# A change to a kernel

A Trainium2 kernel in raw Bass. Each change is traced through the code before it is run; then its result is given, and at the end why.

## The inputs

The reference program's inputs, by name, type and shape:

~~~text
x: float32 [4, 2048, 512]
ctx_768: float32 [4, 77, 384]
L0_xattn_W_text: float32 [512, 512]
L0_xattn_b_text: float32 [512]
L0_xattn_W_audio: float32 [384, 512]
L0_xattn_b_audio: float32 [512]
L0_xattn_W_out: float32 [512, 512]
L0_xattn_b_out: float32 [512]
L0_xattn_g1: float32 [512]
L0_xattn_beta1: float32 [512]
L0_xattn_g2: float32 [512]
L0_xattn_beta2: float32 [512]
L0_xattn_g_out: float32 [512]
L0_xattn_beta_out: float32 [512]
~~~

## The kernel

This version passes the check below. Parts that the changes do not touch are left out, as marked.

~~~python
from contextlib import ExitStack
import concourse.bass as bass
from concourse import mybir
F32 = mybir.dt.float32
F32R = mybir.dt.float32r
ALU = mybir.AluOpType
ACT = mybir.ActivationFunctionType
AX_X = mybir.AxisListType.X
P = 128
EPS = 1e-5
def cross_attention(nc, x, ctx, w_text, b_text, w_audio, b_audio, w_out, b_out,
                    g1, beta1, g2, beta2, g_out, beta_out, out):
    B, L, D = x.shape
    _, S, DA = ctx.shape
    H = w_text.shape[1]
    KD, KA, KH = D // P, DA // P, H // P
    SCALE = float(H) ** -0.5
    assert D == H == 4 * P and DA % P == 0 and S < P
    T = 2
    ROWS = T * P
    STEPS = B * L // ROWS
    PER_BATCH = L // ROWS
    BS = B * S
    KEYS = [(at, min(P, BS - at)) for at in range(0, BS, P)]
    SW = S + 3
    SC = S + 1
    X_AT, X_ROW = 16, D + 32
    B_AT = 512 - P - SW
    QUAD_AT, QUAD_W = B_AT + SW - 1, D + 2
    LIN_B, SCORE_B, NX_B = SW - 1, 0, S
    LIN_A, SCORE_A, NX_A = 0, 1, S + 1
    WIDTH = [SW + D] + [D - k * P + SW for k in range(1, KD)]
    OFFSET = [sum(WIDTH[:k]) for k in range(KD)]
    Y_AT = [OFFSET[0] + SW] + OFFSET[1:]
    COLS = sum(WIDTH)
    FEAT_AT = [OFFSET[0]] + [OFFSET[k] + D - k * P for k in range(1, KD)]
    SCORE_AT = [FEAT_AT[0] + SCORE_B] + [FEAT_AT[k] + SCORE_A for k in range(1, KD)]
    LIN_AT = [FEAT_AT[0] + LIN_B] + [FEAT_AT[k] + LIN_A for k in range(1, KD)]
    NX_AT = [FEAT_AT[0] + NX_B] + [FEAT_AT[k] + NX_A for k in range(1, KD)]
    with ExitStack() as stack:
        def sb(name, shape, dt=F32):
            return stack.enter_context(nc.sbuf_tensor(name, shape, dt))
        def sem(name):
            return stack.enter_context(nc.semaphore(name))
        psT = stack.enter_context(nc.psum_tensor("psT", [P, 512], F32))
        psY = stack.enter_context(nc.psum_tensor("psY", [P, T, 1024], F32))
        psE = stack.enter_context(nc.psum_tensor("psE", [P, 512], F32))
        psO = stack.enter_context(nc.psum_tensor("psO", [P, 512], F32))
        psD = stack.enter_context(nc.psum_tensor("psD", [P, 512], F32))
        B_BANK = (psY[:, 0, 0:512], psY[:, 1, 0:512])
        A_BANK = (psY[:, 0, 512:1024], psY[:, 1, 512:1024])
        ident = sb("ident", [P, P])
# ... lines 53 to 57 left out
        score_d = psD[:, 0:BS].rearrange("p (b s) -> p b s", b=B)
        floor = psD[:, BS:BS + 2 * T]
        gain = sb("gain", [P, H])
        shift = sb("shift", [P, H])
        neg_half = sb("neg_half", [P, 4])
        xs_rows = sb("xs", [P, B, T, X_ROW])
        xs = xs_rows[:, :, :, X_AT:X_AT + D]
        x_hi = sb("x_hi", [P, 2, T, D], F32R)
        x_lo = sb("x_lo", [P, 2, T, D], F32R)
        sc = sb("sc", [P, B, T, SC])
        sc_part = sb("sc_part", [P, T, SC])
        stat = sb("stat", [P, B, 2 * T])
        stat_eps = sb("stat_eps", [P, B, 2 * T])
        rstd = sb("rstd", [P, B, 2 * T])
        logits = sb("logits", [P, 2, T, S])
        neg_max = sb("neg_max", [P, B, T])
        S_A = P - S
        S_B = S - S_A
        prob = psD[:, BS + 2 * T:BS + 2 * T + T * S].rearrange("p (t s) -> p t s", t=T)
        parts = sb("parts", [P, T, 2 * S], F32R)
        prob_sum = sb("prob_sum", [P, B, T])
        inv_sum = sb("inv_sum", [P, B, T])
        parts_t = sb("parts_t", [P, 2, T, 2, P], F32R)
        hid = sb("hid", [P, 2, T, H])
        shift2 = sb("shift2", [P, B, T])
        zs = sb("zs", [P, B, T, H])
        waste_dve = sb("waste_dve", [P, 4, H + 32], mybir.dt.bfloat16)
        waste_act = sb("waste_act", [P, 2, H], mybir.dt.bfloat16)
        VECS = (g1, g2, beta2, b_audio, beta1, b_text)
# ... lines 87 to 89 left out
        bt_rows = sb("bt_rows", [P, H])
# ... lines 91 to 110 left out
        def borrow(where, n):
            used[where] += n
            assert used[where] <= room[where].shape[1]
            return room[where][:, used[where] - n:used[where]]
# ... lines 115 to 130 left out
        val_a, val_b = wo_hi, wo_lo
# ... lines 132 to 157 left out
        W_BANK = (psT[:], B_BANK[0], psD[:], psO[:])
        V_BANK = (A_BANK[0], A_BANK[1], B_BANK[1], psE[:])
        VAL_BANK = (psT[:], B_BANK[0], A_BANK[1])
        KSQ = (kSq0, A_BANK[1][:, 0:BS], B_BANK[1][:, 0:BS], psE[:, 0:BS])
        M_BANK = (B_BANK[0], A_BANK[0], psO[:], A_BANK[1])
        C_BANK, D_BANK = psE[:], psD[:]
        x_loaded = [[sem(f"x_loaded{b}{t}") for t in range(T)] for b in range(B)]
        out_stored = [sem(f"out_stored{b}") for b in range(B)]
        xT_psum, x_hi_ready, x_lo_ready = sem("xT_psum"), sem("x_hi_ready"), sem("x_lo_ready")
        projB_psum, proj_psum = sem("projB_psum"), sem("proj_psum")
        part_ready, sc_ready, quad_ready = sem("part_ready"), sem("sc_ready"), sem("quad_ready")
        stat_ready = sem("stat_ready")
        rstd_ready = sem("rstd_ready")
        logits_ready = sem("logits_ready")
        max_ready = sem("max_ready")
        prob_ready = sem("prob_ready")
        inv_ready, probT_psum = sem("inv_ready"), sem("probT_psum")
        prob_hi_ready, prob_lo_ready = sem("prob_hi_ready"), sem("prob_lo_ready")
        parts_t_ready = sem("parts_t_ready")
        mix_psum, hid_ready, sq_ready = sem("mix_psum"), sem("hid_ready"), sem("sq_ready")
        shift2_ready = sem("shift2_ready")
        z_ready, zg_ready, out_ready = sem("z_ready"), sem("zg_ready"), sem("out_ready")
        LAST = STEPS - 1
        GAIN_P, SHIFT_P, MIX_P = psT[:], B_BANK[0], A_BANK[1]
        gain_p_ready, shift_p_ready, early_gain, gained_ready, out_tail = sem("gain_p_ready"), sem("shift_p_ready"), sem("early_gain"), sem("gained_ready"), sem("out_tail")
        PLACES = ((True, val_a, 0, 0, S), (True, val_a, S, 0, S_A), (True, val_b, 0, S_A, S), (False, val_b, S_B, 0, S))
        def segments(n):
            at, w = KEYS[n]
            for high, dst, row, first, last in PLACES:
                for q in range(B):
                    lo, hi = max(q * S + first, at), min(q * S + last, at + w)
                    if lo < hi:
                        yield high, dst, q, row + lo - q * S - first, lo - at, hi - lo
        SEGMENTS = sum(1 for n in range(len(KEYS)) for _ in segments(n))
        f32 = lambda ap: ap.bitcast(F32)
        def written_out(body):
            for s in range(1, STEPS + 1):
                body(s % B, s // B, lambda lag, s=s: lag <= s < STEPS + (1 if lag > 0 else 0))
        def pipeline(eng, body, first):
            for b in range(1, B):
                body(b, 0, lambda lag, b=b: b - lag >= 0)
            for k in range(1, first):
                for b in range(B):
                    body(b, k, lambda lag, s=k * B + b: s - lag >= 0)
            with eng.Fori(first, STEPS // B) as i:
                for b in range(B):
                    body(b, i, lambda lag: True)
            body(0, STEPS // B, lambda lag: lag > 0)
        assert T == 2 and B == 4
        def wait_if_positive(eng, s, per, i, const):
            value = per * B * i + const
            if isinstance(i, int) and value <= 0:
                return
            eng.wait_ge(s, value)
        block = stack.enter_context(nc.Block())
        @block.sync
        def _(sp):
# ... lines 215 to 231 left out
            def body(b, i, live):
                if live(0):
                    if isinstance(i, int) and i == 0:
                        if b == 0:
                            sp.wait_ge(wtT_psum, KH)
                            sp.wait_ge(lin_ready, 2)
                        if b == 1:
                            copy_gram(0)
                            sp.wait_ge(lin_ready, KD)
                        if b == 2:
                            for k in range(1, KD):
                                copy_gram(k)
                            sp.wait_ge(wo_ready, KH)
                    for t in range(T):
                        wait_if_positive(sp, hid_ready, T, i, T * (b - B) + t + 1)
                        src = x[b, bass.ds(i * ROWS, ROWS), :].rearrange("(p t) d -> p t d", t=T)[:, t, :]
                        sp.dma_start(xs[:, b, t, :], src).then_inc(x_loaded[b][t], 16)
                if isinstance(i, int) and (i, b) == (0, B - 1):
                    sp.wait_ge(val_psum, len(KEYS))
                    for n in range(len(KEYS)):
                        sp.wait_ge(val_hi_ready, n + 1)
                        sp.wait_ge(val_lo_ready, n + 1)
                        for high, dst, q, row, at, w in segments(n):
                            src = f32(vb_hi) if high else vbuf
                            sp.dma_start(f32(dst[row:row + w, q, :]), src[at:at + w, n, :]).then_inc(val_placed, 16)
                if live(6):
                    q, j = (b - 6) % B, i + (b - 6) // B
                    wait_if_positive(sp, out_ready, T, i, T * (b - 6) + T)
                    dst = out[q, bass.ds(j * ROWS, ROWS), :].rearrange("(p t) d -> p t d", t=T)
                    sp.dma_start(dst, zs[:, q, :, :]).then_inc(out_stored[q], 16)
# ... lines 262 to 265 left out
            with sp.Fori(2, STEPS // B) as i:
                for b in range(B):
                    body(b, i, lambda lag: True)
            for b in range(3):
                body(b, STEPS // B, lambda lag: lag > 3)
            for q, t, done, count in ((LAST - 2, 0, out_ready, T * (LAST - 2) + 1), (LAST - 1, 0, out_tail, 1),
                                      (LAST - 1, 1, out_tail, 2), (LAST, 0, out_tail, 3),
                                      (LAST - 2, 1, out_ready, T * (LAST - 2) + 2), (LAST, 1, out_tail, 4)):
                sp.wait_ge(done, count)
                dst = out[q % B, bass.ds(q // B * ROWS, ROWS), :].rearrange("(p t) d -> p t d", t=T)[:, t, :]
                sp.dma_start(dst, zs[:, q % B, t, :]).then_inc(out_stored[q % B], 16)
            for b in range(B):
                sp.wait_ge(out_stored[b], 16 * (PER_BATCH + (1 if b >= B - 3 else 0)))
        @block.gpsimd
        def _(pool):
            nc.gpsimd.memset(ident[:], 1.0).then_inc(pool_own, 1)
            nc.gpsimd.memset(mean_of, 1.0 / H).then_inc(ones_ready, 1)
            nc.gpsimd.memset(ones, 1.0).then_inc(ones_ready, 1)
# ... lines 284 to 299 left out
            def keys_lo(k):
                pool.wait_ge(vT_ready, k + 1)
                pool.wait_ge(vT_hi_ready, k + 1)
                nc.gpsimd.tensor_tensor(vT_lo[:, k, :], vT[:, k, :], f32(vT_hi[:, k, :]), ALU.subtract).then_inc(vT_lo_ready, 1)
            def out_lo(k):
                pool.wait_ge(wo_hi_ready, k + 1)
                nc.gpsimd.tensor_tensor(wo_lo[:, k, :], wo[:, k, :], f32(wo_hi[:, k, :]), ALU.subtract).then_inc(wo_ready, 1)
# ... lines 307 to 329 left out
            def gain_of(b, i, t, lag):
                q = (b - lag) % B
                wait_if_positive(pool, z_ready, T, i, T * (b - lag) + t + 1)
                nc.gpsimd.tensor_tensor(zs[:, q, t, :], zs[:, q, t, :], gain[:], ALU.mult).then_inc(zg_ready, 1)
            def shift_of(b, i, t, lag):
                q = (b - lag) % B
                wait_if_positive(pool, zg_ready, T, i, T * (b - lag) + t + 1)
                nc.gpsimd.tensor_tensor(zs[:, q, t, :], zs[:, q, t, :], shift[:], ALU.add).then_inc(out_ready, 1)
            def body(b, i, live):
                if live(2) or live(4):
                    wait_if_positive(pool, stat_ready, 1, i, b - 1)
                    nc.gpsimd.tensor_tensor(rstd[:, b, :], stat_eps[:, b, :], neg_half[:], ALU.pow).then_inc(rstd_ready, 1)
                if live(4):
                    q = (b - 4) % B
                    wait_if_positive(pool, rstd_ready, 1, i, b - 1)
                    nc.gpsimd.tensor_tensor(shift2[:, q, :], sc[:, q, :, S], rstd[:, b, T:2 * T], ALU.mult).then_inc(shift2_ready, 1)
                if live(5):
                    gain_of(b, i, 1, 5)
                    shift_of(b, i, 1, 5)
                if isinstance(i, int) and i == STEPS // B:
                    pool.wait_ge(early_gain, 1)
                    nc.gpsimd.tensor_tensor(zs[:, b, 0, :], zs[:, b, 0, :], shift[:], ALU.add).then_inc(out_ready, 1)
                elif live(4):
                    gain_of(b, i, 0, 4)
                    shift_of(b, i, 0, 4)
            written_out(body)
            def root(n, q, at, w):
                pool.wait_ge(stat_ready, n)
                nc.gpsimd.tensor_tensor(rstd[:, q, at:at + w], stat_eps[:, q, at:at + w], neg_half[:, 0:w], ALU.pow).then_inc(rstd_ready, 1)
            def mean_shift(n, j):
                pool.wait_ge(rstd_ready, n)
                nc.gpsimd.tensor_tensor(shift2[:, j % B, :], sc[:, j % B, :, S], rstd[:, j % B, T:2 * T], ALU.mult).then_inc(shift2_ready, 1)
            root(STEPS, (LAST + 2) % B, 0, 2 * T)
            mean_shift(STEPS, LAST - 2)
            def late_gain(j, t):
                pool.wait_ge(z_ready, T * j + t + 1)
                nc.gpsimd.tensor_tensor(zs[:, j % B, t, :], zs[:, j % B, t, :], gain[:], ALU.mult).then_inc(zg_ready, 1)
            def late_shift(j, t):
                pool.wait_ge(zg_ready, T * j + t)
                nc.gpsimd.tensor_tensor(zs[:, j % B, t, :], zs[:, j % B, t, :], shift[:], ALU.add).then_inc(out_ready, 1)
            late_gain(LAST - 3, 1)
            late_shift(LAST - 3, 1)
            late_gain(LAST - 2, 0)
            late_shift(LAST - 2, 0)
            root(STEPS + 1, (LAST - 1) % B, T, T)
            late_gain(LAST - 2, 1)
            root(STEPS + 2, LAST % B, T, T)
            late_shift(LAST - 2, 1)
        @block.scalar
        def _(act):
            for n, v in enumerate(VECS):
# ... lines 381 to 383 left out
            def load_row(row, v, loaded):
                act.dma_start(row[:], v.rearrange("(a h) -> a h", a=1).to_broadcast([P, H])).then_inc(loaded, 16)
# ... lines 386 to 396 left out
            def out_hi(n):
                act.wait_ge(wo_loaded[n], 16)
                for k in (2 * n, 2 * n + 1):
                    nc.scalar.activation(wo_hi[:, k, :], wo[:, k, :], ACT.Copy).then_inc(wo_hi_ready, 1)
# ... lines 401 to 445 left out
            def hi_part(b, i, t):
                wait_if_positive(act, xT_psum, T, i, T * b + t + 1)
                wait_if_positive(act, proj_psum, T, i, T * (b - 2) + t + 1)
                nc.scalar.activation(x_hi[:, b % 2, t, :], psT[:], ACT.Copy).then_inc(x_hi_ready, 1)
# ... lines 450 to 460 left out
            def square(b, i, t):
                q = (b - 3) % B
                wait_if_positive(act, hid_ready, T, i, T * (b - 3) + t + 1)
                wait_if_positive(act, sq_ready, T, i, T * (b - 4) + t + 1)
                nc.scalar.activation(waste_act[:, t, :], hid[:, (b - 3) % 2, t, :], ACT.Square,
                                     bias=sc[:, q, t, S:S + 1],
                                     accum_out=stat[:, (b + 1) % B, T + t:T + t + 1]).then_inc(sq_ready, 1)
            def normalise(b, i, t):
                q = (b - 4) % B
                wait_if_positive(act, shift2_ready, 1, i, b - 3)
                stored = i + (b - 4) // B
                if t == 0 and (not isinstance(stored, int) or stored > 0):
                    act.wait_ge(out_stored[q], 16 * stored)
                nc.scalar.activation(zs[:, q, t, :], hid[:, b % 2, t, :], ACT.Identity,
                                     bias=shift2[:, q, t:t + 1], scale=rstd[:, b, T + t:T + t + 1]).then_inc(z_ready, 1)
            def exponentials(b, i):
                q = (b - 2) % B
                wait_if_positive(act, max_ready, 1, i, b - 1)
                wait_if_positive(act, prob_lo_ready, 1, i, b - 2)
                for t in range(T):
                    nc.scalar.activation(prob[:, t, :], logits[:, b % 2, t, :], ACT.Exp,
                                         bias=neg_max[:, q, t:t + 1],
                                         accum_out=prob_sum[:, q, t:t + 1]).then_inc(prob_ready, 1)
            def prob_round(b, i):
                wait_if_positive(act, prob_ready, T, i, T * (b - 2) + T)
                wait_if_positive(act, probT_psum, 1, i, b - 2)
                nc.scalar.activation(parts[:, :, S_B:S_B + S], prob, ACT.Copy).then_inc(prob_hi_ready, 1)
            def parts_out(b, i):
                wait_if_positive(act, probT_psum, 1, i, b - 1)
                wait_if_positive(act, mix_psum, T, i, T * (b - 4) + T)
                nc.scalar.activation(parts_t[:, b % 2, :, :, :].rearrange("p t h r -> p (t h r)"), psE[:], ACT.Copy).then_inc(parts_t_ready, 1)
            def body(b, i, live):
                if live(0):
                    hi_part(b, i, 0)
                else:
                    params(GAIN_P, gain, x_lo_ready, T * STEPS, gain_p_ready)
                if live(3):
                    square(b, i, 0)
                if live(4):
                    normalise(b, i, 0)
                if live(2):
                    exponentials(b, i)
                    prob_round(b, i)
                if live(0):
                    hi_part(b, i, 1)
                if live(2):
                    parts_out(b, i)
                if live(3):
                    square(b, i, 1)
                if live(4):
                    normalise(b, i, 1)
            def params(where, row, freed, count, made):
                act.wait_ge(freed, count)
                nc.scalar.activation(where, row[:], ACT.Copy).then_inc(made, 1)
            written_out(body)
            END = STEPS // B
            params(SHIFT_P, shift, quad_ready, T * LAST + 1, shift_p_ready)
            normalise(1, END, 0)
            exponentials(1, END)
            prob_round(1, END)
            parts_out(1, END)
            square(1, END, 0)
            square(1, END, 1)
            normalise(1, END, 1)
            for t in range(T):
                square(2, END, t)
        @block.vector
        def _(dve):
            own = [0]
# ... lines 530 to 555 left out
            def linear(k):
                nc.vector.tensor_tensor_reduce(out=waste_dve[:, k, 0:H], in0=wt[:, k, :], in1=bt_rows[:], scale=2.0, scalar=0.0,
                                               op0=ALU.mult, op1=ALU.add, accum_out=lin[:, k:k + 1]).then_inc(lin_ready, 1)
# ... lines 559 to 569 left out
            def lo_part(b, i, t):
                wait_if_positive(dve, x_hi_ready, T, i, T * b + t + 1)
                nc.vector.tensor_tensor(x_lo[:, b % 2, t, :], psT[:], f32(x_hi[:, b % 2, t, :]),
                                        ALU.subtract).then_inc(x_lo_ready, 1)
# ... lines 574 to 642 left out
            def part_of_scores(b, i, t):
                q = (b - 1) % B
                wait_if_positive(dve, projB_psum, T, i, T * (b - 1) + t + 1)
                nc.vector.tensor_tensor(sc_part[:, t, :], psY[:, t, B_AT:B_AT + SC], score_c[:, q, :], ALU.add).then_inc(part_ready, 1)
            def scores_and_quad(b, i, t):
                q = (b - 1) % B
                wait_if_positive(dve, proj_psum, T, i, T * (b - 1) + t + 1)
                wait_if_positive(dve, part_ready, T, i, T * (b - 1) + t + 1)
                at = 512 + D - P + SCORE_A
                nc.vector.tensor_tensor(sc[:, q, t, :], psY[:, t, at:at + SC], sc_part[:, t, :], ALU.add).then_inc(sc_ready, 1)
                nc.vector.tensor_tensor_reduce(out=waste_dve[:, t, 0:QUAD_W], in0=psY[:, t, QUAD_AT:QUAD_AT + QUAD_W],
                                               in1=xs_rows[:, q, t, X_AT - 1:X_AT + D + 1], scale=1.0, scalar=sums[:, 6:7],
                                               op0=ALU.mult, op1=ALU.add,
                                               accum_out=stat[:, (b + 1) % B, t:t + 1]).then_inc(quad_ready, 1)
            def guard(b, i, live):
                if live(2):
                    wait_if_positive(dve, quad_ready, T, i, T * (b - 2) + T)
                wait_if_positive(dve, sq_ready, T, i, T * (b - 4) + T)
                nc.vector.scalar_tensor_tensor(stat_eps[:, b, :], stat[:, b, :], H * EPS, floor, ALU.add, ALU.max).then_inc(stat_ready, 1)
            def residual(b, i, t, mixed=None):
                q = (b - 3) % B
                wait_if_positive(dve, mix_psum, T, i, T * (b - 3) + t + 1)
                wait_if_positive(dve, inv_ready, 1, i, b - 2)
                wait_if_positive(dve, z_ready, T, i, T * (b - 5) + t + 1)
                nc.vector.scalar_tensor_tensor(hid[:, (b - 3) % 2, t, :], psO[:] if mixed is None else mixed, inv_sum[:, q, t:t + 1],
                                               xs[:, q, t, :], ALU.mult, ALU.add).then_inc(hid_ready, 1)
            def shifted_logits(b, i):
                q = (b - 2) % B
                wait_if_positive(dve, rstd_ready, 1, i, b - 1)
                wait_if_positive(dve, sc_ready, T, i, T * (b - 2) + T)
                wait_if_positive(dve, prob_ready, T, i, T * (b - 4) + T)
                for t in range(T):
                    nc.vector.scalar_tensor_tensor(logits[:, b % 2, t, :], sc[:, q, t, 0:S], rstd[:, b, t:t + 1],
                                                   score_d[:, q, :], ALU.mult, ALU.add).then_inc(logits_ready, 1)
                wait_if_positive(dve, logits_ready, T, i, T * (b - 2) + T)
                nc.vector.reduce_max(neg_max[:, q, :], logits[:, b % 2, :, :], axis=AX_X, negate=True).then_inc(max_ready, 1)
            def inverse_sum(b, i):
                q = (b - 2) % B
                wait_if_positive(dve, prob_ready, T, i, T * (b - 2) + T)
                nc.vector.reciprocal(inv_sum[:, q, :], prob_sum[:, q, :]).then_inc(inv_ready, 1)
            def prob_rest(b, i):
                wait_if_positive(dve, prob_hi_ready, 1, i, b - 1)
                nc.vector.tensor_tensor(parts[:, :, S_B + S:2 * S], prob[:, :, 0:S_A], f32(parts[:, :, S_B:S_B + S_A]), ALU.subtract)
                nc.vector.tensor_tensor(parts[:, :, 0:S_B], prob[:, :, S_A:S], f32(parts[:, :, S_B + S_A:S_B + S]),
                                        ALU.subtract).then_inc(prob_lo_ready, 1)
            def body(b, i, live):
                if live(2):
                    scores_and_quad(b - 1, i, 1)
                if live(2) or live(4):
                    guard(b, i, live)
                if live(3):
                    residual(b, i, 0)
                if live(0):
                    lo_part(b, i, 0)
                if live(2):
                    shifted_logits(b, i)
                if live(1):
                    part_of_scores(b, i, 0)
                    scores_and_quad(b, i, 0)
                if live(2):
                    prob_rest(b, i)
                if live(3):
                    residual(b, i, 1)
                if live(0):
                    lo_part(b, i, 1)
                if live(2):
                    inverse_sum(b, i)
                    if not live(0):
                        dve.wait_ge(gain_p_ready, 1)
                        wait_if_positive(dve, z_ready, T, i, T * (b - 4) + 1)
                        nc.vector.tensor_tensor(zs[:, b, 0, :], zs[:, b, 0, :], GAIN_P, ALU.mult).then_inc(early_gain, 1)
                if live(1):
                    part_of_scores(b, i, 1)
            def gained(j, t):
                q = j % B
                dve.wait_ge(hid_ready, T * j + t + 1)
                dve.wait_ge(out_stored[q], 16 * (PER_BATCH - 1))
                nc.vector.scalar_tensor_tensor(zs[:, q, t, :], hid[:, j % 2, t, :], sc[:, q, t, S:S + 1], GAIN_P,
                                               ALU.add, ALU.mult).then_inc(gained_ready, 1)
            def scaled(j, t, roots, gains):
                q = j % B
                dve.wait_ge(shift_p_ready, 1)
                dve.wait_ge(rstd_ready, roots)
                dve.wait_ge(gained_ready, gains)
                nc.vector.scalar_tensor_tensor(zs[:, q, t, :], zs[:, q, t, :], rstd[:, q, T + t:T + t + 1], SHIFT_P,
                                               ALU.mult, ALU.add).then_inc(out_tail, 1)
            def late_guard(j, at, w, squares):
                dve.wait_ge(sq_ready, squares)
                nc.vector.scalar_tensor_tensor(stat_eps[:, j % B, at:at + w], stat[:, j % B, at:at + w], H * EPS, floor[:, 0:w],
                                               ALU.add, ALU.max).then_inc(stat_ready, 1)
            written_out(body)
            END = STEPS // B
            scores_and_quad(0, END, 1)
            guard(1, END, lambda lag: True)
            residual(1, END, 0)
            shifted_logits(1, END)
            residual(1, END, 1)
            inverse_sum(1, END)
            prob_rest(1, END)
            gained(LAST - 1, 0)
            gained(LAST - 1, 1)
            residual(2, END, 0)
            late_guard(LAST - 1, T, T, T * LAST)
            residual(2, END, 1, MIX_P)
            scaled(LAST - 1, 0, STEPS + 1, 1)
            gained(LAST, 0)
            late_guard(LAST, T, T, T * STEPS)
            scaled(LAST - 1, 1, STEPS + 1, 2)
            gained(LAST, 1)
            scaled(LAST, 0, STEPS + 2, 3)
            scaled(LAST, 1, STEPS + 2, 4)
        @block.tensor
        def _(pe):
            def parts3(a_hi, a_lo, b_hi, b_lo):
                return (a_hi, b_hi), (a_hi, b_lo), (a_lo, b_hi)
            def keep_busy(count, bank):
                for n in range(count):
                    nc.tensor.matmul(bank[:, 0:P], ident[:], ident[:], start=True, stop=True)
# ... lines 761 to 869 left out
            PASSES = [(a, w, k) for k in (1, 0, 2, 3) for a, w in parts3(x_hi, x_lo, proj_hi, proj_lo)]
            def transpose_prob(b, i):
                wait_if_positive(pe, prob_lo_ready, 1, i, b - 1)
                wait_if_positive(pe, parts_t_ready, 1, i, b - 2)
                for t in range(T):
                    nc.tensor.transpose(psE[:, 2 * t * P:(2 * t + 1) * P], f32(parts[:, t, S_B:2 * S]), ident[:])
                    last = nc.tensor.transpose(psE[:, (2 * t + 1) * P:(2 * t + 2) * P], f32(parts[:, t, 0:P]), ident[:])
                last.then_inc(probT_psum, 1)
            def project(b, i, t, between=None):
                q, par = (b - 1) % B, (b - 1) % 2
                if isinstance(i, int) and (i, b, t) == (0, 2, 0):
                    pe.wait_ge(t_copied, 2 * 16 * KD)
                wait_if_positive(pe, x_lo_ready, T, i, T * (b - 1) + t + 1)
                wait_if_positive(pe, quad_ready, T, i, T * (b - 2) + t + 1)
                first = isinstance(i, int) and (i, b, t) == (0, 1, 0)
                if first:
                    pe.wait_ge(m_lo, 1)
                for n, (part, w) in enumerate(parts3(x_hi, x_lo, proj_hi, proj_lo)):
                    last = nc.tensor.matmul(psY[:, t, B_AT:512], part[:, par, t, 0:P], w[:, q, 0:SW + P],
                                            start=(n == 0), stop=(n == 2))
                last.then_inc(projB_psum, 1)
                for n, (part, w, k) in enumerate(PASSES):
                    if first and n % 3 == 0:
                        pe.wait_ge(m_lo, k + 1)
                    if n == 3 and between is not None:
                        between(b, i)
                    at, n0 = (SW + P, D - P) if k == 0 else (OFFSET[k], WIDTH[k])
                    to = 512 + max(k - 1, 0) * P
                    last = nc.tensor.matmul(psY[:, t, to:to + n0], part[:, par, t, k * P:(k + 1) * P],
                                            w[:, q, at:at + n0], start=(n == 0), stop=(n == len(PASSES) - 1))
                last.then_inc(proj_psum, 1)
            def mix(b, i, t, lag, mixed=None):
                q = (b - lag) % B
                wait_if_positive(pe, parts_t_ready, 1, i, b - lag + 1)
                if isinstance(i, int) and (i, b, t) == (0, 2, 0):
                    pe.wait_ge(val_placed, 16 * SEGMENTS)
                if mixed is None:
                    wait_if_positive(pe, hid_ready, T, i, T * (b - lag) + t)
                for n, (v, rows) in enumerate(((val_a, P), (val_b, S + S_B))):
                    last = nc.tensor.matmul(psO[:] if mixed is None else mixed, parts_t[0:rows, (b - lag) % 2, t, n, :], v[0:rows, q, :],
                                            start=(n == 0), stop=(n == 1))
                last.then_inc(mix_psum, 1)
            def body(b, i, live):
                if live(0):
                    transpose_x(b, i, 0)
                if live(1):
                    project(b, i, 0)
                if live(3):
                    mix(b, i, 1, 3)
                if live(0):
                    transpose_x(b, i, 1)
                if live(1):
                    project(b, i, 1, transpose_prob if live(2) else None)
                if live(2):
                    mix(b, i, 0, 2)
            pipeline(pe, body, 1)
            END = STEPS // B
            keep_busy(5, psE[:, T * P:512])
            mix(1, END, 1, 3)
            keep_busy(3, psE[:, T * P:512])
            pe.wait_ge(quad_ready, T * STEPS)
            transpose_prob(1, END)
            mix(1, END, 0, 2)
            mix(2, END, 1, 3, MIX_P)
_PRE = "L0_xattn_"
_INS = ["x", "ctx_768"] + [_PRE + n for n in ("W_text", "b_text", "W_audio", "b_audio", "W_out", "b_out",
                                              "g1", "beta1", "g2", "beta2", "g_out", "beta_out")]
def kernel(**inputs):
# ... lines 938 to 943 left out
    for name in _INS:
        a = _np.ascontiguousarray(inputs[name])
        arrays[f"in_{name}_dram"] = a
        args.append(nc.dram_tensor(f"in_{name}_dram", a.shape, _mybir.dt.from_np(a.dtype), kind="ExternalInput").ap())
    shape = inputs["x"].shape
    args.append(nc.dram_tensor("out_dram", shape, _mybir.dt.float32, kind="ExternalOutput").ap())
# ... lines 950 to 953 left out
~~~

## The check

Each version is built for the chip and then run in the instruction-level simulator with its race detector on. The run must end, and the outputs must be finite and agree with the reference within bounds. A version can fail by a data race, a semaphore race, a deadlock, NaN or inf, wrong values, a read of memory that it has not written, or a refusal by the build. The simulator fills memory that was never written with NaN and refuses most reads of bytes that still belong to an earlier tile.

## Change 1, to the kernel above

~~~diff
--- before.py
+++ after.py
@@ -76,6 +76,8 @@
         prob = psD[:, BS + 2 * T:BS + 2 * T + T * S].rearrange("p (t s) -> p t s", t=T)
         parts = sb("parts", [P, T, 2 * S], F32R)
         prob_sum = sb("prob_sum", [P, B, T])
+        mean_sum = sb("mean_sum", [P, 2, T])
+        eps_sum = sb("eps_sum", [P, 2, T])
         inv_sum = sb("inv_sum", [P, B, T])
         parts_t = sb("parts_t", [P, 2, T, 2, P], F32R)
         hid = sb("hid", [P, 2, T, H])
@@ -178,8 +180,13 @@
         shift2_ready = sem("shift2_ready")
         z_ready, zg_ready, out_ready = sem("z_ready"), sem("zg_ready"), sem("out_ready")
         LAST = STEPS - 1
-        GAIN_P, SHIFT_P, MIX_P = psT[:], B_BANK[0], A_BANK[1]
-        gain_p_ready, shift_p_ready, early_gain, gained_ready, out_tail = sem("gain_p_ready"), sem("shift_p_ready"), sem("early_gain"), sem("gained_ready"), sem("out_tail")
+        GAIN_P, SHIFT_P = psT[:], B_BANK[0]
+        SUM_P = {(LAST - 1, 0): psO[:], (LAST - 1, 1): A_BANK[0], (LAST, 0): A_BANK[1], (LAST, 1): B_BANK[1]}
+        gain_p_ready, shift_p_ready, gained_ready, out_tail = sem("gain_p_ready"), sem("shift_p_ready"), sem("gained_ready"), sem("out_tail")
+        weight_ready, sums_ready = sem("weight_ready"), sem("sums_ready")
+        def weight(j, t):
+            n = T * (j - LAST + 1) + t
+            return bt_rows[:, n * P:(n + 1) * P]
         PLACES = ((True, val_a, 0, 0, S), (True, val_a, S, 0, S_A), (True, val_b, 0, S_A, S), (False, val_b, S_B, 0, S))
         def segments(n):
             at, w = KEYS[n]
@@ -191,8 +198,8 @@
         SEGMENTS = sum(1 for n in range(len(KEYS)) for _ in segments(n))
         f32 = lambda ap: ap.bitcast(F32)
         def written_out(body):
-            for s in range(1, STEPS + 1):
-                body(s % B, s // B, lambda lag, s=s: lag <= s < STEPS + (1 if lag > 0 else 0))
+            for s in range(1, STEPS):
+                body(s % B, s // B, lambda lag, s=s: lag <= s)
         def pipeline(eng, body, first):
             for b in range(1, B):
                 body(b, 0, lambda lag, b=b: b - lag >= 0)
@@ -202,7 +209,6 @@
             with eng.Fori(first, STEPS // B) as i:
                 for b in range(B):
                     body(b, i, lambda lag: True)
-            body(0, STEPS // B, lambda lag: lag > 0)
         assert T == 2 and B == 4
         def wait_if_positive(eng, s, per, i, const):
             value = per * B * i + const
@@ -266,14 +272,22 @@
             with sp.Fori(2, STEPS // B) as i:
                 for b in range(B):
                     body(b, i, lambda lag: True)
-            for b in range(3):
+            for b in range(2):
                 body(b, STEPS // B, lambda lag: lag > 3)
-            for q, t, done, count in ((LAST - 2, 0, out_ready, T * (LAST - 2) + 1), (LAST - 1, 0, out_tail, 1),
-                                      (LAST - 1, 1, out_tail, 2), (LAST, 0, out_tail, 3),
-                                      (LAST - 2, 1, out_ready, T * (LAST - 2) + 2), (LAST, 1, out_tail, 4)):
+            def store(j, t, done, count):
                 sp.wait_ge(done, count)
-                dst = out[q % B, bass.ds(q // B * ROWS, ROWS), :].rearrange("(p t) d -> p t d", t=T)[:, t, :]
-                sp.dma_start(dst, zs[:, q % B, t, :]).then_inc(out_stored[q % B], 16)
+                dst = out[j % B, bass.ds(j // B * ROWS, ROWS), :].rearrange("(p t) d -> p t d", t=T)
+                if t is None:
+                    sp.dma_start(dst, zs[:, j % B, :, :]).then_inc(out_stored[j % B], 16)
+                else:
+                    sp.dma_start(dst[:, t, :], zs[:, j % B, t, :]).then_inc(out_stored[j % B], 16)
+            store(LAST - 2, 1, out_tail, 1)
+            store(LAST - 1, 0, out_tail, 2)
+            store(LAST - 3, None, out_ready, T * (LAST - 3) + T)
+            store(LAST - 1, 1, out_tail, 3)
+            store(LAST, 0, out_tail, 4)
+            store(LAST, 1, out_tail, 5)
+            store(LAST - 2, 0, out_ready, T * (LAST - 2) + 1)
             for b in range(B):
                 sp.wait_ge(out_stored[b], 16 * (PER_BATCH + (1 if b >= B - 3 else 0)))
         @block.gpsimd
@@ -346,10 +360,7 @@
                 if live(5):
                     gain_of(b, i, 1, 5)
                     shift_of(b, i, 1, 5)
-                if isinstance(i, int) and i == STEPS // B:
-                    pool.wait_ge(early_gain, 1)
-                    nc.gpsimd.tensor_tensor(zs[:, b, 0, :], zs[:, b, 0, :], shift[:], ALU.add).then_inc(out_ready, 1)
-                elif live(4):
+                if live(4):
                     gain_of(b, i, 0, 4)
                     shift_of(b, i, 0, 4)
             written_out(body)
@@ -359,22 +370,28 @@
             def mean_shift(n, j):
                 pool.wait_ge(rstd_ready, n)
                 nc.gpsimd.tensor_tensor(shift2[:, j % B, :], sc[:, j % B, :, S], rstd[:, j % B, T:2 * T], ALU.mult).then_inc(shift2_ready, 1)
-            root(STEPS, (LAST + 2) % B, 0, 2 * T)
-            mean_shift(STEPS, LAST - 2)
             def late_gain(j, t):
                 pool.wait_ge(z_ready, T * j + t + 1)
                 nc.gpsimd.tensor_tensor(zs[:, j % B, t, :], zs[:, j % B, t, :], gain[:], ALU.mult).then_inc(zg_ready, 1)
             def late_shift(j, t):
-                pool.wait_ge(zg_ready, T * j + t)
+                pool.wait_ge(zg_ready, T * j + t + 1)
                 nc.gpsimd.tensor_tensor(zs[:, j % B, t, :], zs[:, j % B, t, :], shift[:], ALU.add).then_inc(out_ready, 1)
+            root(STEPS - 1, (LAST + 1) % B, 0, 2 * T)
+            mean_shift(STEPS - 1, LAST - 3)
+            late_gain(LAST - 4, 1)
+            late_shift(LAST - 4, 1)
+            root(STEPS, (LAST + 2) % B, 0, 1)
+            late_gain(LAST - 3, 0)
+            root(STEPS + 1, (LAST + 2) % B, 1, 2 * T - 1)
+            mean_shift(STEPS + 1, LAST - 2)
+            late_shift(LAST - 3, 0)
             late_gain(LAST - 3, 1)
+            root(STEPS + 2, (LAST - 1) % B, T, T)
             late_shift(LAST - 3, 1)
+            root(STEPS + 3, LAST % B, T, 1)
             late_gain(LAST - 2, 0)
+            root(STEPS + 4, LAST % B, T + 1, 1)
             late_shift(LAST - 2, 0)
-            root(STEPS + 1, (LAST - 1) % B, T, T)
-            late_gain(LAST - 2, 1)
-            root(STEPS + 2, LAST % B, T, T)
-            late_shift(LAST - 2, 1)
         @block.scalar
         def _(act):
             for n, v in enumerate(VECS):
@@ -492,8 +509,6 @@
             def body(b, i, live):
                 if live(0):
                     hi_part(b, i, 0)
-                else:
-                    params(GAIN_P, gain, x_lo_ready, T * STEPS, gain_p_ready)
                 if live(3):
                     square(b, i, 0)
                 if live(4):
@@ -514,16 +529,54 @@
                 nc.scalar.activation(where, row[:], ACT.Copy).then_inc(made, 1)
             written_out(body)
             END = STEPS // B
+            def sum_weight(j, t):
+                act.wait_ge(prob_ready, T * j + t + 1)
+                nc.scalar.activation(weight(j, t), ident[:], ACT.Copy, scale=prob_sum[:, j % B, t:t + 1]).then_inc(weight_ready, 1)
+            def last_exponential(t):
+                act.wait_ge(max_ready, LAST + t + 1)
+                act.wait_ge(prob_lo_ready, LAST + t)
+                act.wait_ge(stat_ready, STEPS + 1)
+                nc.scalar.activation(prob[:, t, :], logits[:, LAST % 2, t, :], ACT.Exp, bias=neg_max[:, LAST % B, t:t + 1],
+                                     accum_out=prob_sum[:, LAST % B, t:t + 1]).then_inc(prob_ready, 1)
+            def last_round(t):
+                act.wait_ge(prob_ready, T * LAST + t + 1)
+                act.wait_ge(probT_psum, LAST)
+                nc.scalar.activation(parts[:, t, S_B:S_B + S], prob[:, t, :], ACT.Copy).then_inc(prob_hi_ready, 1)
+            def last_parts_out(t):
+                act.wait_ge(probT_psum, LAST + t + 1)
+                act.wait_ge(mix_psum, T * (LAST - 1))
+                nc.scalar.activation(parts_t[:, LAST % 2, t, :, :].rearrange("p h r -> p (h r)"),
+                                     psE[:, 2 * t * P:2 * (t + 1) * P], ACT.Copy).then_inc(parts_t_ready, 1)
+            def sum_square(j, t):
+                act.wait_ge(mix_psum, T * j + t + 1)
+                act.wait_ge(sums_ready, 2 * (j - LAST + 1) + 1)
+                act.wait_ge(sq_ready, T * (j - 1) + t + 1)
+                nc.scalar.activation(waste_act[:, t, :], SUM_P[j, t], ACT.Square, bias=mean_sum[:, j - LAST + 1, t:t + 1],
+                                     accum_out=stat[:, j % B, T + t:T + t + 1]).then_inc(sq_ready, 1)
+            params(GAIN_P, gain, x_lo_ready, T * STEPS, gain_p_ready)
+            square(0, END, 0)
+            normalise(0, END, 0)
+            exponentials(0, END)
+            prob_round(0, END)
+            sum_weight(LAST - 1, 0)
+            normalise(0, END, 1)
+            parts_out(0, END)
+            sum_weight(LAST - 1, 1)
+            square(0, END, 1)
+            last_exponential(0)
+            last_round(0)
             params(SHIFT_P, shift, quad_ready, T * LAST + 1, shift_p_ready)
+            sum_weight(LAST, 0)
+            sum_square(LAST - 1, 0)
+            last_exponential(1)
+            last_round(1)
+            sum_square(LAST - 1, 1)
+            last_parts_out(0)
+            sum_weight(LAST, 1)
+            sum_square(LAST, 0)
+            last_parts_out(1)
             normalise(1, END, 0)
-            exponentials(1, END)
-            prob_round(1, END)
-            parts_out(1, END)
-            square(1, END, 0)
-            square(1, END, 1)
-            normalise(1, END, 1)
-            for t in range(T):
-                square(2, END, t)
+            sum_square(LAST, 1)
         @block.vector
         def _(dve):
             own = [0]
@@ -659,12 +712,12 @@
                     wait_if_positive(dve, quad_ready, T, i, T * (b - 2) + T)
                 wait_if_positive(dve, sq_ready, T, i, T * (b - 4) + T)
                 nc.vector.scalar_tensor_tensor(stat_eps[:, b, :], stat[:, b, :], H * EPS, floor, ALU.add, ALU.max).then_inc(stat_ready, 1)
-            def residual(b, i, t, mixed=None):
+            def residual(b, i, t):
                 q = (b - 3) % B
                 wait_if_positive(dve, mix_psum, T, i, T * (b - 3) + t + 1)
                 wait_if_positive(dve, inv_ready, 1, i, b - 2)
                 wait_if_positive(dve, z_ready, T, i, T * (b - 5) + t + 1)
-                nc.vector.scalar_tensor_tensor(hid[:, (b - 3) % 2, t, :], psO[:] if mixed is None else mixed, inv_sum[:, q, t:t + 1],
+                nc.vector.scalar_tensor_tensor(hid[:, (b - 3) % 2, t, :], psO[:], inv_sum[:, q, t:t + 1],
                                                xs[:, q, t, :], ALU.mult, ALU.add).then_inc(hid_ready, 1)
             def shifted_logits(b, i):
                 q = (b - 2) % B
@@ -707,17 +760,23 @@
                     lo_part(b, i, 1)
                 if live(2):
                     inverse_sum(b, i)
-                    if not live(0):
-                        dve.wait_ge(gain_p_ready, 1)
-                        wait_if_positive(dve, z_ready, T, i, T * (b - 4) + 1)
-                        nc.vector.tensor_tensor(zs[:, b, 0, :], zs[:, b, 0, :], GAIN_P, ALU.mult).then_inc(early_gain, 1)
                 if live(1):
                     part_of_scores(b, i, 1)
+            written_out(body)
+            END = STEPS // B
             def gained(j, t):
                 q = j % B
+                dve.wait_ge(gain_p_ready, 1)
                 dve.wait_ge(hid_ready, T * j + t + 1)
                 dve.wait_ge(out_stored[q], 16 * (PER_BATCH - 1))
                 nc.vector.scalar_tensor_tensor(zs[:, q, t, :], hid[:, j % 2, t, :], sc[:, q, t, S:S + 1], GAIN_P,
+                                               ALU.add, ALU.mult).then_inc(gained_ready, 1)
+            def gained_sum(j, t):
+                q = j % B
+                dve.wait_ge(sq_ready, T * j + t + 1)
+                dve.wait_ge(sums_ready, 2 * (j - LAST + 1) + 1)
+                dve.wait_ge(out_stored[q], 16 * (PER_BATCH - 1))
+                nc.vector.scalar_tensor_tensor(zs[:, q, t, :], SUM_P[j, t], mean_sum[:, j - LAST + 1, t:t + 1], gain[:],
                                                ALU.add, ALU.mult).then_inc(gained_ready, 1)
             def scaled(j, t, roots, gains):
                 q = j % B
@@ -726,31 +785,68 @@
                 dve.wait_ge(gained_ready, gains)
                 nc.vector.scalar_tensor_tensor(zs[:, q, t, :], zs[:, q, t, :], rstd[:, q, T + t:T + t + 1], SHIFT_P,
                                                ALU.mult, ALU.add).then_inc(out_tail, 1)
-            def late_guard(j, at, w, squares):
-                dve.wait_ge(sq_ready, squares)
-                nc.vector.scalar_tensor_tensor(stat_eps[:, j % B, at:at + w], stat[:, j % B, at:at + w], H * EPS, floor[:, 0:w],
+            def score_guard(at, w, quads):
+                q = (LAST + 2) % B
+                dve.wait_ge(quad_ready, quads)
+                if at + w > T:
+                    dve.wait_ge(sq_ready, T * (LAST - 1))
+                nc.vector.scalar_tensor_tensor(stat_eps[:, q, at:at + w], stat[:, q, at:at + w], H * EPS, floor[:, 0:w],
                                                ALU.add, ALU.max).then_inc(stat_ready, 1)
-            written_out(body)
-            END = STEPS // B
+            def sum_guard(j, t, w):
+                dve.wait_ge(sq_ready, T * j + t + w)
+                dve.wait_ge(sums_ready, 2 * (j - LAST + 1) + 2)
+                nc.vector.tensor_tensor(stat_eps[:, j % B, T + t:T + t + w], stat[:, j % B, T + t:T + t + w],
+                                        eps_sum[:, j - LAST + 1, t:t + w], ALU.add).then_inc(stat_ready, 1)
+            def sums_of(j):
+                q, n = j % B, j - LAST + 1
+                dve.wait_ge(prob_ready, T * j + T)
+                nc.vector.tensor_tensor(mean_sum[:, n, :], sc[:, q, :, S], prob_sum[:, q, :], ALU.mult).then_inc(sums_ready, 1)
+                nc.vector.scalar_tensor_tensor(eps_sum[:, n, :], prob_sum[:, q, :], H * EPS, prob_sum[:, q, :],
+                                               ALU.mult, ALU.mult).then_inc(sums_ready, 1)
+            def last_logits(t):
+                q, r = LAST % B, (LAST + 2) % B
+                dve.wait_ge(rstd_ready, STEPS + t)
+                dve.wait_ge(sc_ready, T * LAST + t + 1)
+                nc.vector.scalar_tensor_tensor(logits[:, LAST % 2, t, :], sc[:, q, t, 0:S], rstd[:, r, t:t + 1], score_d[:, q, :],
+                                               ALU.mult, ALU.add).then_inc(logits_ready, 1)
+                dve.wait_ge(logits_ready, T * LAST + t + 1)
+                nc.vector.reduce_max(neg_max[:, q, t:t + 1], logits[:, LAST % 2, t, :], axis=AX_X, negate=True).then_inc(max_ready, 1)
+            def last_rest(t):
+                dve.wait_ge(prob_hi_ready, LAST + t + 1)
+                nc.vector.tensor_tensor(parts[:, t, S_B + S:2 * S], prob[:, t, 0:S_A], f32(parts[:, t, S_B:S_B + S_A]), ALU.subtract)
+                nc.vector.tensor_tensor(parts[:, t, 0:S_B], prob[:, t, S_A:S], f32(parts[:, t, S_B + S_A:S_B + S]),
+                                        ALU.subtract).then_inc(prob_lo_ready, 1)
+            scores_and_quad(-1, END, 1)
+            guard(0, END, lambda lag: True)
+            residual(0, END, 0)
+            shifted_logits(0, END)
+            part_of_scores(0, END, 0)
+            scores_and_quad(0, END, 0)
+            prob_rest(0, END)
+            score_guard(0, 1, T * LAST + 1)
+            residual(0, END, 1)
+            last_logits(0)
+            part_of_scores(0, END, 1)
             scores_and_quad(0, END, 1)
-            guard(1, END, lambda lag: True)
-            residual(1, END, 0)
-            shifted_logits(1, END)
-            residual(1, END, 1)
-            inverse_sum(1, END)
-            prob_rest(1, END)
-            gained(LAST - 1, 0)
-            gained(LAST - 1, 1)
-            residual(2, END, 0)
-            late_guard(LAST - 1, T, T, T * LAST)
-            residual(2, END, 1, MIX_P)
-            scaled(LAST - 1, 0, STEPS + 1, 1)
-            gained(LAST, 0)
-            late_guard(LAST, T, T, T * STEPS)
-            scaled(LAST - 1, 1, STEPS + 1, 2)
-            gained(LAST, 1)
-            scaled(LAST, 0, STEPS + 2, 3)
-            scaled(LAST, 1, STEPS + 2, 4)
+            score_guard(1, 2 * T - 1, T * STEPS)
+            sums_of(LAST - 1)
+            gained(LAST - 2, 1)
+            last_rest(0)
+            last_logits(1)
+            scaled(LAST - 2, 1, STEPS + 1, 1)
+            gained_sum(LAST - 1, 0)
+            last_rest(1)
+            sums_of(LAST)
+            sum_guard(LAST - 1, 0, T)
+            gained_sum(LAST - 1, 1)
+            scaled(LAST - 1, 0, STEPS + 2, 2)
+            sum_guard(LAST, 0, 1)
+            scaled(LAST - 1, 1, STEPS + 2, 3)
+            gained_sum(LAST, 0)
+            scaled(LAST, 0, STEPS + 3, 4)
+            sum_guard(LAST, 1, 1)
+            gained_sum(LAST, 1)
+            scaled(LAST, 1, STEPS + 4, 5)
         @block.tensor
         def _(pe):
             def parts3(a_hi, a_lo, b_hi, b_lo):
@@ -875,7 +971,7 @@
                     nc.tensor.transpose(psE[:, 2 * t * P:(2 * t + 1) * P], f32(parts[:, t, S_B:2 * S]), ident[:])
                     last = nc.tensor.transpose(psE[:, (2 * t + 1) * P:(2 * t + 2) * P], f32(parts[:, t, 0:P]), ident[:])
                 last.then_inc(probT_psum, 1)
-            def project(b, i, t, between=None):
+            def project(b, i, t, between=None, passes_before=3):
                 q, par = (b - 1) % B, (b - 1) % 2
                 if isinstance(i, int) and (i, b, t) == (0, 2, 0):
                     pe.wait_ge(t_copied, 2 * 16 * KD)
@@ -891,22 +987,21 @@
                 for n, (part, w, k) in enumerate(PASSES):
                     if first and n % 3 == 0:
                         pe.wait_ge(m_lo, k + 1)
-                    if n == 3 and between is not None:
+                    if n == passes_before and between is not None:
                         between(b, i)
                     at, n0 = (SW + P, D - P) if k == 0 else (OFFSET[k], WIDTH[k])
                     to = 512 + max(k - 1, 0) * P
                     last = nc.tensor.matmul(psY[:, t, to:to + n0], part[:, par, t, k * P:(k + 1) * P],
                                             w[:, q, at:at + n0], start=(n == 0), stop=(n == len(PASSES) - 1))
                 last.then_inc(proj_psum, 1)
-            def mix(b, i, t, lag, mixed=None):
+            def mix(b, i, t, lag):
                 q = (b - lag) % B
                 wait_if_positive(pe, parts_t_ready, 1, i, b - lag + 1)
                 if isinstance(i, int) and (i, b, t) == (0, 2, 0):
                     pe.wait_ge(val_placed, 16 * SEGMENTS)
-                if mixed is None:
-                    wait_if_positive(pe, hid_ready, T, i, T * (b - lag) + t)
+                wait_if_positive(pe, hid_ready, T, i, T * (b - lag) + t)
                 for n, (v, rows) in enumerate(((val_a, P), (val_b, S + S_B))):
-                    last = nc.tensor.matmul(psO[:] if mixed is None else mixed, parts_t[0:rows, (b - lag) % 2, t, n, :], v[0:rows, q, :],
+                    last = nc.tensor.matmul(psO[:], parts_t[0:rows, (b - lag) % 2, t, n, :], v[0:rows, q, :],
                                             start=(n == 0), stop=(n == 1))
                 last.then_inc(mix_psum, 1)
             def body(b, i, live):
@@ -924,13 +1019,39 @@
                     mix(b, i, 0, 2)
             pipeline(pe, body, 1)
             END = STEPS // B
-            keep_busy(5, psE[:, T * P:512])
-            mix(1, END, 1, 3)
-            keep_busy(3, psE[:, T * P:512])
-            pe.wait_ge(quad_ready, T * STEPS)
-            transpose_prob(1, END)
-            mix(1, END, 0, 2)
-            mix(2, END, 1, 3, MIX_P)
+            def weighted(j, t):
+                pe.wait_ge(weight_ready, T * (j - LAST + 1) + t + 1)
+                if j == LAST:
+                    pe.wait_ge(quad_ready, T * STEPS)
+                elif t == 0:
+                    pe.wait_ge(hid_ready, T * (LAST - 1))
+                else:
+                    pe.wait_ge(quad_ready, T * LAST + 1)
+                nc.tensor.matmul(SUM_P[j, t], weight(j, t), xs[:, j % B, t, :], start=True, stop=False)
+            def mix_on(j, t):
+                pe.wait_ge(parts_t_ready, j + 1 if j < LAST else LAST + t + 1)
+                for n, (v, rows) in enumerate(((val_a, P), (val_b, S + S_B))):
+                    last = nc.tensor.matmul(SUM_P[j, t], parts_t[0:rows, j % 2, t, n, :], v[0:rows, j % B, :],
+                                            start=False, stop=(n == 1))
+                last.then_inc(mix_psum, 1)
+            def last_transposes(t):
+                pe.wait_ge(prob_lo_ready, LAST + t + 1)
+                pe.wait_ge(parts_t_ready, LAST + t)
+                nc.tensor.transpose(psE[:, 2 * t * P:(2 * t + 1) * P], f32(parts[:, t, S_B:2 * S]), ident[:])
+                nc.tensor.transpose(psE[:, (2 * t + 1) * P:(2 * t + 2) * P], f32(parts[:, t, 0:P]), ident[:]).then_inc(probT_psum, 1)
+            project(0, END, 0)
+            mix(0, END, 1, 3)
+            project(0, END, 1, transpose_prob, 6)
+            weighted(LAST - 1, 0)
+            mix_on(LAST - 1, 0)
+            weighted(LAST - 1, 1)
+            last_transposes(0)
+            mix_on(LAST - 1, 1)
+            weighted(LAST, 0)
+            mix_on(LAST, 0)
+            last_transposes(1)
+            weighted(LAST, 1)
+            mix_on(LAST, 1)
 _PRE = "L0_xattn_"
 _INS = ["x", "ctx_768"] + [_PRE + n for n in ("W_text", "b_text", "W_audio", "b_audio", "W_out", "b_out",
                                               "g1", "beta1", "g2", "beta2", "g_out", "beta_out")]
~~~

### Trace

**Step 1. Hunks in order.**
- SBUF: `mean_sum` and `eps_sum`, each [128,2,2] F32.
- Names: `MIX_P` and `early_gain` go. `SUM_P` maps four tiles to psO, A_BANK[0], A_BANK[1] and B_BANK[1]. `weight_ready` and `sums_ready` are added. `weight` slices `bt_rows` into four 128-column pieces.
- `written_out` stops at s = STEPS-1, and `pipeline` loses its tail body.
- SP: two tail bodies, then seven stores.
- Pool: the early_gain branch goes. `late_shift` waits one higher. Roots are split.
- ACT: new tail with diagonal weights, per-t exponentials, and squares read from PSUM.
- DVE: `residual` loses `mixed`. `gained_sum`, `sums_of`, `score_guard`, `sum_guard`, `last_logits` and `last_rest` are added.
- PE: `passes_before`, `weighted`, `mix_on`, `last_transposes`.

Write N = STEPS, so LAST = N-1. N is a multiple of 4, so LAST, LAST-1, LAST-2 and LAST-3 use slots 3, 2, 1 and 0.

**Step 2. Is the algebra equal?** Before, hid = mix/sum + x, the square is taken of hid + sc[S], and H*EPS is added. Now the bank holds sum*x + mix. `mean_sum` is sc[S]*sum, and `eps_sum` is sum*H*EPS*sum. Every term scales by sum (or sum squared), so the power -1/2 cancels it. `weight(j,t)` is ident scaled by prob_sum per partition, a diagonal lhsT, so lhsT.T @ xs is sum[p]*xs[p,:]. `sum_guard` drops the floor, but a square sum plus a positive eps needs none. The values agree.

**Step 3. Do stat and rstd counts line up?** Guard at step s makes stat_ready s-1. The written-out bodies end at N-2, and `guard(0, END)` gives N-1. The two score guards give N and N+1, and the three sum guards give N+2, N+3 and N+4. Pool roots wait N-1 through N+4 in that order, and each raises rstd_ready to the same number. `last_logits(t)` waits N+t and reads slot (LAST+2)%4 = 1, columns 0 and 1, which are written by root N (column 0) and root N+1 (columns 1 to 3). `scaled` waits N+1, N+2, N+2, N+3, N+4, each matching its slot's root. Closed.

`score_guard(1, 3, ...)` pairs stat columns 1..3 with floor columns 0..2. Could a shifted floor matter? If the halves differ, column 1 still gets a score-half floor. Column 2 gets floor[1], as the old `late_guard` at=T already applied floor[0:2] to the square columns. Column 3 gets floor[2] from the square half.

**Step 4. Pool counts.** After step N-1, zg_ready is 2(LAST-4)+1. `late_gain(LAST-4,1)` makes it 2(LAST-4)+2, equal to the wait T*j+t+1 in `late_shift`. The later gains alternate in order up to 2(LAST-2)+1. shift2_ready is N-4, then N-3 (`mean_shift(STEPS-1, ...)`), then N-2. `normalise(0, END, ·)` needs N-3 and `normalise(1, END, 0)` needs N-2. z_ready ends at 2(LAST-2)+1, which `late_gain(LAST-2, 0)` takes.

**Step 5. psD, shared by floor, score_d and prob.** DVE touches it in guard, shifted_logits, prob_rest, score_guard(0), last_logits(0), score_guard(1), last_rest(0), last_logits(1), last_rest(1). The Trainium skill's PSUM page makes any two engines on one bank and quadrant a collision, reads included.
- `exponentials(0, END)` waits max_ready LAST. The next DVE use is prob_rest, which waits prob_hi_ready LAST.
- `last_exponential(0)` waits max_ready LAST+1, prob_lo_ready LAST and stat_ready N+1. The last of these covers score_guard(1)'s floor read. last_rest(0) then waits prob_hi LAST+1.
- `last_exponential(1)` waits max LAST+2 and prob_lo LAST+1. last_rest(1) waits prob_hi LAST+2.

Every alternation is fenced.

**Step 6. Other banks.**
- psO: `weighted(LAST-1,0)` waits hid_ready 2LAST-2, which is residual of LAST-2 at t=1, the last psO reader.
- A_BANK[0]: quad_ready T*LAST+1 is after the t=0 quad read.
- A_BANK[1] and B_BANK[1]: quad_ready 2N is after the t=1 quad read.
- B_BANK[0]: SHIFT_P waits T*LAST+1.
- psT: GAIN_P waits x_lo_ready 2N.
- psE: `last_transposes(0)` waits parts_t_ready LAST. The second waits LAST+1, after `last_parts_out(0)` has read the other half. `last_parts_out(1)` waits probT LAST+2.

ACT reads SUM_P after mix_psum, and DVE reads it after sq_ready of the same tile, so they do not overlap. Each group starts once and fills a whole bank, so no start clears another group's bits.

**Step 7. Mix operands.** mix_psum reaches 2LAST-2 with `mix(0, END, 1, 3)`. The missing mix of LAST-1 at t=0 is `mix_on(LAST-1,0)`, giving 2LAST-1, then 2LAST, 2LAST+1 and 2LAST+2. `sum_square` waits T*j+t+1, the same. `parts_t[:, 1]` is overwritten after mix_psum 2(LAST-1), when LAST-2 is consumed. parts is rewritten after probT LAST, and per t afterwards.

**Step 8. Who writes the new reads?** weight: ACT, in order (LAST-1,0), (LAST-1,1), (LAST,0), (LAST,1), counts 1..4, matched by PE. `bt_rows` was last printed as read by `linear` in DVE setup; ACT is far behind it through max_ready. mean_sum waits sums_ready 1 and 3, eps_sum 2 and 4. DVE's own reads of sc in `sums_of` follow sc_ready waits of 2LAST (shifted_logits) and 2LAST+2 (last_logits(1)). The sums of LAST-2 still come from inv_sum, made at step N-1, as inv_ready N-2 asks. `logits[:, 1]` is free because prob_hi LAST implies the earlier exponentials ended.

**Step 9. Can the queues cycle?**
- PE project t=1 holds transpose_prob at pass 6 for prob_lo LAST. DVE reaches prob_rest using only LAST's t=0 projections and earlier steps' ones, and ACT reaches prob_round using residual(0, END, 0), which needs an earlier mix.
- DVE score_guard(1) needs square(0, END, 1), placed before last_exponential(0).
- DVE gained_sum(LAST-1,0) needs sum_square(LAST-1,0), placed before last_exponential(1), and needs PE only up to mix_on(LAST-1,0).
- sum_square(LAST-1,1) needs last_transposes(0), fed by last_rest(0), which is ahead on DVE.
- sum_square(LAST,0) needs sums_ready 3. sums_of(LAST) waits prob_ready 2LAST+2, already issued by ACT.
- mix_on(LAST,1) needs last_parts_out(1), issued before normalise(1).

No cycle.

**Step 10. Stores.** SP bodies 0 and 1 store LAST-5 and LAST-4. Slots 2 and 3 are thus at 16(PER_BATCH-1) before gained_sum passes. `normalise(1, END, 0)` waits out_stored[1] for 16(PER_BATCH-1) while store(LAST-2,1) may be adding. Could that addition stand in for the older store? It follows `gained(LAST-2,1)`, which waited for the same value, so it cannot. Likewise for slot 3 at t=1. Final counts: slot 0 one store, the others two, as the last wait asks. out_tail runs 1..5, all from DVE.

**Step 11. Operand legality.** Each DVE instruction has at most one PSUM tensor: gained_sum uses the SBUF gain, scaled uses SHIFT_P with zs. Pool touches only SBUF. Matmul widths are 512 into one bank. F32 then F32R operands share one accumulation group; both add fp32 into PSUM, and the Trainium skill states no bar. SBUF growth is tens of bytes. Parts of the helpers are left out (`transpose_x`, `link` and others), and the borrowing of buffers is not printed.

**Step 12. Weighing.** No fault was found. The riskiest new access is last_exponential's write into psD beside floor reads, closed by `act.wait_ge(stat_ready, STEPS + 1)`. What remains is the mixed-type accumulation and hidden use of `bt_rows`. The forecast is a pass.

Verdict before the run: it passes the check (chance of passing: 83 in 100).

### Result

The version passed the check. It also gave the right result on a Trainium2 chip.

## Why change 1 passed

A near version failed with a data race:

~~~text
PsumBankConflict: PSUM bank conflict (core 0): DVE READ(psD) and the earlier Activation WRITE(psD) both use PSUM bank 7, partitions 0-31, and nothing orders them: the earlier instruction is Activation instruction #370 and engine DVE is only synchronized with Activation instructions through #369.
Prior Instruction I-1629 : ACT Activation wait:S[prob_lo_ready]>=31 out=[dt.float32@psD_set+312:[[512, 128], [1, 77]], dt.float32@prob_sum_set+6:[[8, 128], [1, 1]]] in=[dt.float32@logits_set+154:[[308, 128], [1, 77]], dt.float32@neg_max_set+6:[[8, 128], [1, 1]], 1, 0] func=ActivationFunctionType.Exp  update:S[prob_ready]++1
[cut]
~~~

From that version to this one:

~~~diff
--- before.py
+++ after.py
@@ -535,5 +535,6 @@
             def last_exponential(t):
                 act.wait_ge(max_ready, LAST + t + 1)
-                act.wait_ge(prob_lo_ready, LAST)
+                act.wait_ge(prob_lo_ready, LAST + t)
+                act.wait_ge(stat_ready, STEPS + 1)
                 nc.scalar.activation(prob[:, t, :], logits[:, LAST % 2, t, :], ACT.Exp, bias=neg_max[:, LAST % B, t:t + 1],
                                      accum_out=prob_sum[:, LAST % B, t:t + 1]).then_inc(prob_ready, 1)
~~~

The weakest place is the first split exponential, `last_exponential(0)`. It writes `prob` in psD, the bank that also holds `floor` and `score_d`. Its `max_ready` wait of LAST + 1 is met by `last_logits(0)`, yet DVE reads `floor` again afterwards in `score_guard(1, 2 * T - 1, T * STEPS)`.

The near version's message fits this. Output `psD_set+312`, width 77 and `prob_sum_set+6` identify t = 0 of slot 3, and the wait of 31 gives LAST = 31. DVE was synchronized only through Activation #369, likely `square(0, END, 1)`, whose count `score_guard` awaits. The message does not name the DVE instruction, but that guard holds the only DVE read of psD between `last_logits(0)` and `last_rest(0)`, and both of those are ordered against the write.

At t = 0, `LAST + t` is still 31, so the line that cures the reported pair is `act.wait_ge(stat_ready, STEPS + 1)`. `guard(0, END, ...)` brings the count to 31, and the two score guards bring it to 32 and 33. The wait of 33 therefore follows the last `floor` read. DVE's next psD access, `last_rest(0)`, waits for `prob_hi_ready` LAST + 1, after the exponential and rounding.

The deciding rule is in the message and in the Trainium skill's PSUM page: two engines on one bank and quadrant must be ordered, even at different columns. The new wait closes no cycle, because `square(0, END, 1)` is issued before it on ACT. The passing version also ran correctly on the chip; no chip run of the near version is shown.

The trace in hindsight. The forecast was right. Step 5 decided it: it listed DVE's psD accesses in order and tied `stat_ready` N+1 to "score_guard(1)'s floor read". Step 12 named the write into psD as the riskiest access and quoted the line that closes it, which is the line the near version lacked. Step 9 rightly found that the guard's `square(0, END, 1)` is issued ahead of `last_exponential(0)`. Step 8 rested on left-out lines for other uses of `bt_rows`, and step 3 on the unprinted contents of `floor`, leaving its shifted columns open. The simulator pass and the correct chip result settle those doubts for this run, along with step 11's F32 and F32R operands in one accumulation group.

To carry over. When one step of a pipeline is split per tile, list every remaining access of the other engine to the shared PSUM bank, including small constants kept there, and check that the new writer waits for the last of them that is not itself ordered after the write, rather than for the operand it consumes.
